# A change to a kernel

A Trainium2 kernel in raw Bass. Each change is traced through the code before it is run; then its result is given, and at the end why.

## The inputs

From the reference program:

~~~python
kernel_name = 'mk_gnn_preln_d4_gnn_r8_ff2d4a'
~~~

The reference program's inputs, by name, type and shape:

~~~text
x: float32 [6250, 128]
src: int32 [100000]
dst: int32 [100000]
edge_attr_32: float32 [100000, 32]
edge_attr_4: float32 [100000, 4]
edge_weight: float32 [100000]
edge_weight_n2: float32 [100000]
L0_gnn_ln_gamma: float32 [128]
L0_gnn_ln_beta: float32 [128]
L0_gnn_W_in: float32 [128, 128]
L0_gnn_b_in: float32 [128]
L0_gnn_W_u: float32 [128, 8]
L0_gnn_b_u: float32 [8]
L0_gnn_W_v: float32 [128, 8]
L0_gnn_W_ff: float32 [128, 128]
L0_gnn_b_ff: float32 [128]
L1_gnn_W: float32 [128, 128]
L1_gnn_b: float32 [128]
L1_gnn_gamma: float32 [128]
L1_gnn_beta: float32 [128]
L2_gnn_W1: float32 [128, 128]
L2_gnn_as1: float32 [128]
L2_gnn_ad1: float32 [128]
L2_gnn_b1: float32 [128]
L2_gnn_W2: float32 [128, 128]
L2_gnn_as2: float32 [128]
L2_gnn_ad2: float32 [128]
L2_gnn_b2: float32 [128]
L3_gnn_rad_W1: float32 [32, 128]
L3_gnn_rad_b1: float32 [128]
L3_gnn_rad_W2: float32 [128, 128]
L3_gnn_rad_b2: float32 [128]
L3_gnn_sph_W1: float32 [4, 128]
L3_gnn_sph_b1: float32 [128]
L3_gnn_sph_W2: float32 [128, 128]
L3_gnn_sph_b2: float32 [128]
L3_gnn_Wq: float32 [4, 32, 32]
L3_gnn_Wk: float32 [4, 32, 32]
L3_gnn_Wv: float32 [4, 32, 32]
~~~

## The kernel

This version passes the check below. Parts that the changes do not touch are left out, as marked.

~~~python
from contextlib import ExitStack
import numpy as np
import concourse.bass as bass
from concourse import mybir
F32 = mybir.dt.float32
BF16 = mybir.dt.bfloat16
I32 = mybir.dt.int32
ALU = mybir.AluOpType
ACT = mybir.ActivationFunctionType
AX = mybir.AxisListType
N = 6250
E = 100000
D = 128
NT = 49
NB = 49
KB = 16
EB = 2048
EP = NB * EB
NP = NT * 128
TAIL = N - (NT - 1) * 128
BIG = 1.0e30
NOWHERE = 1000000
GROUPS = [(4 * g, min(4, NT - 4 * g)) for g in range(13)]
class Plan:
    def __init__(self, nc, ctx, name):
        self.nc, self.ctx, self.name = nc, ctx, name
        self.queues = {k: [] for k in ("sync", "gpsimd", "scalar", "vector", "tensor")}
        self.sems, self.counts, self.seen = {}, {}, {}
    def sem(self, key):
        if key not in self.sems:
            self.sems[key] = self.ctx.enter_context(self.nc.semaphore(f"{self.name}_{key}"))
            self.counts[key] = 0
        return self.sems[key]
    def _waits(self, eng, after):
        out, last = [], {}
# ... lines 36 to 38 left out
        for key, value in last.items():
            if self.seen.get((eng, key), 0) < value:
                self.seen[(eng, key)] = value
                out.append((self.sem(key), value))
        return out
    def op(self, eng, fn, after=()):
        sem = self.sem(eng)
        waits = self._waits(eng, after)
        self.counts[eng] += 1
        def emit(e):
            for s, v in waits:
                e.wait_ge(s, v)
            fn(e).then_inc(sem, 1)
        self.queues[eng].append(emit)
        return (eng, self.counts[eng])
    def dma(self, eng, slot, fn, after=()):
        sem = self.sem(slot)
        waits = self._waits(eng, after)
        self.counts[slot] += 16
        def emit(e):
            for s, v in waits:
                e.wait_ge(s, v)
            fn(e).then_inc(sem, 16)
        self.queues[eng].append(emit)
        return (slot, self.counts[slot])
    def raw(self, eng, fn, after=()):
        waits = self._waits(eng, after)
        def emit(e):
            for s, v in waits:
                e.wait_ge(s, v)
            fn(e)
        self.queues[eng].append(emit)
    def finish(self):
        for key, value in self.counts.items():
            if key not in self.queues:
                self.raw("sync", lambda e: None, [(key, value)])
        with self.nc.Block() as block:
            for eng, queue in self.queues.items():
                def run(e, queue=queue):
                    for emit in queue:
                        emit(e)
                on = {"sync": block.sync, "gpsimd": block.gpsimd, "scalar": block.scalar,
                      "vector": block.vector, "tensor": block.tensor}
                on[eng](run)
# ... lines 83 to 86 left out
        self.nc, self.ctx, self.io = nc, ctx, io
        sb = self.sb
        self.x = sb("x_res", [128, NT, 128])
        self.ident = sb("ident", [128, 128])
        self.iota = sb("iota", [128, 128])
        self.jt = sb("jt", [128, NT])
        self.tb = sb("tb", [128, NT])
        self.t0 = sb("t0", [1, NB + 1], I32)
        self.dinv = sb("dinv", [128, NT])
        self.srcS = sb("srcS", [128, NB * KB], I32)
        self.dstS = sb("dstS", [128, NB, KB])
# ... lines 98 to 103 left out
        self.sums = [self.dram(f"sums{r}", (NP + 128, D)) for r in range(4)]
        self.gfr = self.dram("gfr", (2, NB, 128))
    def dram(self, name, shape, dt=F32):
        return self.nc.dram_tensor(name, shape, dt, kind="Internal").ap()
    def sb(self, name, shape, dt=F32, ctx=None):
        return (ctx or self.ctx).enter_context(self.nc.sbuf_tensor(name, shape, dt))
    def ps(self, name, shape, ctx):
        return ctx.enter_context(self.nc.psum_tensor(name, shape, F32))
def setup(net):
    nc, io = net.nc, net.io
    with ExitStack() as ctx:
# ... lines 115 to 119 left out
        raw = net.sb("su_raw", [128, NB, KB], I32, ctx=ctx)
# ... lines 121 to 152 left out
def masks(net, ctx):
    m = {k: net.sb("m_" + k, [128, NB, KB], ctx=ctx) for k in ("MF", "MB", "FM", "LM", "isl")}
    nc = net.nc
    with ExitStack() as c2:
# ... lines 157 to 172 left out
        t1 = p.op("tensor", lambda e: e.matmul(pa[:], sh[:], net.dstS[:, :, KB - 1], start=True, stop=True), [g1])
        t2 = p.op("tensor", lambda e: e.matmul(pb[:], sh2[:], net.dstS[:, :, 0], start=True, stop=True), [g2])
# ... lines 175 to 177 left out
        v2 = p.op("vector", lambda e: e.tensor_copy(nxt[:, :, 0:KB - 1], net.dstS[:, :, 1:KB]))
        v3 = p.op("vector", lambda e: e.tensor_scalar(prev[:, :, 0], pa[:], sen[:, 0:1], None, ALU.add), [t1, s2])
# ... lines 180 to 200 left out
        p.finish()
    return m
def layernorm(net, p, src, c2, name, after):
# ... lines 204 to 212 left out
    r = p.op("vector", lambda e: e.reciprocal(rs[:], rs[:]), [s])
    n = p.op("vector", lambda e: e.scalar_tensor_tensor(nb[:], mv[:, :, 0], -1.0, rs[:], ALU.mult, ALU.mult), [r])
    return rs, nb, n
def nodes(net, kind, dinv=None):
    nc, io = net.nc, net.io
    nm = f"n{kind}"
    H = {0: 8, 1: 0, 2: 1, 3: 1, 4: 0}[kind]
    W = {0: 136, 1: 128, 2: 129, 3: 129, 4: 128}[kind]
    tab = net.tabs[str(kind)]
    with ExitStack() as c2:
# ... lines 223 to 228 left out
        ready = []
        if kind == 0:
            Wm, k = load("W", [128, 128], io["L0_gnn_W_in"]); ready.append(k)
            Wa = net.sb(nm + "Wa", [128, 16], ctx=c2)
            ready.append(p.dma("sync", "w_a", lambda e: e.dma_start(Wa[:, 0:8], io["L0_gnn_W_u"])))
            ready.append(p.dma("sync", "w_a", lambda e: e.dma_start(Wa[:, 8:16], io["L0_gnn_W_v"])))
            gam, k = load("gam", [128, 1], col(io["L0_gnn_ln_gamma"])); ready.append(k)
            bet, k = load("bet", [128, 1], col(io["L0_gnn_ln_beta"])); ready.append(k)
            bcol, k = load("bcol", [128, 1], col(io["L0_gnn_b_in"])); ready.append(k)
            brow, k = load("brow", [128, 128], row_bcast(io["L0_gnn_b_in"], 128)); ready.append(k)
            burow, k = load("burow", [128, 8], row_bcast(io["L0_gnn_b_u"], 128)); ready.append(k)
        elif kind == 1:
            Wm, k = load("W", [128, 128], io["L1_gnn_W"]); ready.append(k)
        elif kind in (2, 3):
            s = str(kind - 1)
            Wm, k = load("W", [128, 128], io["L2_gnn_W" + s]); ready.append(k)
            Wa = net.sb(nm + "Wa", [128, 2], ctx=c2)
            ready.append(p.dma("sync", "w_a", lambda e: e.dma_start(Wa[:, 0:1], col(io["L2_gnn_as" + s]))))
            ready.append(p.dma("sync", "w_a", lambda e: e.dma_start(Wa[:, 1:2], col(io["L2_gnn_ad" + s]))))
        else:
            Wm = net.sb(nm + "W", [128, 384], ctx=c2)
            z = p.op("vector", lambda e: e.memset(Wm[:], 0.0))
            for j, w in enumerate(("Wq", "Wk", "Wv")):
                for h in range(4):
                    ready.append(p.dma("sync", "w_q", lambda e, j=j, w=w, h=h: e.dma_start(
                        Wm[32 * h:32 * h + 32, 128 * j + 32 * h:128 * j + 32 * h + 32], io["L3_gnn_" + w][h]), [z]))
        hn = net.sb(nm + "hn", [128, NT, 128], ctx=c2)
        if kind == 3:
            hsrc, hready = net.aux[:].rearrange("p (t c) -> p t c", c=128), [None] * NT
        else:
            rs, nb, n0 = layernorm(net, p, net.x, c2, nm + "l", ())
            hready = [p.op("scalar", lambda e, t=t: e.activation(hn[:, t, :], net.x[:, t, :], ACT.Relu, bias=nb[:, t:t + 1], scale=rs[:, t:t + 1]), [n0]) for t in range(NT)]
            if kind == 0:
                rs2, nb2, n2 = layernorm(net, p, hn, c2, nm + "m", [[x] for x in hready])
                hready = [p.op("scalar", lambda e, t=t: e.activation(hn[:, t, :], hn[:, t, :], ACT.Identity, bias=nb2[:, t:t + 1], scale=rs2[:, t:t + 1]), [n2]) for t in range(NT)]
            hsrc = hn
        hT = net.sb(nm + "hT", [128, 2, 512], ctx=c2)
        gT = net.sb(nm + "gT", [128, 2, 512], ctx=c2)
        TB = net.sb(nm + "TB", [128, 2, 4, W], ctx=c2)
        P1 = [net.ps(f"{nm}P1{i}", [128, 4, 128], c2) for i in range(2)]
        P2 = net.ps(nm + "P2", [128, 512], c2) if H else None
# ... lines 270 to 276 stand in the diff
        hTfree, gTfree = [None, None], [None, None]
        n3 = 0
        sv = net.sv if H else None
        def group(g, t0, nt):
            nonlocal free2, free4, n3
            s = g % 2
            for j in range(nt):
                a = p.op("tensor", lambda e, j=j: e.transpose(P1[s][:, j, :], hsrc[:, t0 + j, :], net.ident[:]), [hready[t0 + j], free1[s]])
            L = nt * 128
            if kind == 0:
                ev = p.op("vector", lambda e: e.tensor_scalar(hT[:, s, 0:L], P1[s][:, 0:nt, :].rearrange("p a b -> p (a b)"), gam[:], bet[:], ALU.mult, ALU.add), [a, hTfree[s]] + ready)
            else:
                ev = p.op("vector", lambda e: e.tensor_copy(hT[:, s, 0:L], P1[s][:, 0:nt, :].rearrange("p a b -> p (a b)")), [a, hTfree[s]])
            free1[s] = ev
            if H:
                a = p.op("tensor", lambda e: e.matmul(P2[:, 0:L], Wm[:], hT[:, s, 0:L], start=True, stop=True), [ev, free2] + ready)
                if kind == 0:
                    e2 = p.op("scalar", lambda e: e.activation(gT[:, s, 0:L], P2[:, 0:L], ACT.Identity, bias=bcol[:]), [a, gTfree[s]] + ready)
                else:
                    e2 = p.op("scalar", lambda e: e.copy(gT[:, s, 0:L], P2[:, 0:L]), [a, gTfree[s]])
                free2 = e2
            fin = []
            if kind == 4:
                for j in range(nt):
                    b = n3 % 3
                    n3 += 1
                    a = p.op("tensor", lambda e, b=b, j=j: e.matmul(P3[b][:, 0:384], hT[:, s, 128 * j:128 * j + 128], Wm[:], start=True, stop=True), [ev, *(free3[b] or []), *ready])
                    eng = "scalar" if j % 2 else "vector"
                    def out(to, b, lo, hi, eng=eng):
                        return lambda e: (e.copy if eng == "scalar" else e.tensor_copy)(to, P3[b][:, lo:hi])
                    c = p.op(eng, out(TB[:, s, j, :], b, 0, 128), [a, stored[s]])
                    d = p.op(eng, out(net.kv[:, (t0 + j) * 256:(t0 + j + 1) * 256], b, 128, 384))
# ... lines 309 to 311 left out
            else:
                b = n3 % 3
                n3 += 1
                for j in range(nt):
                    a = p.op("tensor", lambda e, j=j, b=b: e.matmul(P3[b][:, 128 * j:128 * j + 128], hT[:, s, 128 * j:128 * j + 128], Wm[:], start=True, stop=True), [ev, free3[b]] + ready)
                hTfree[s] = a
                src = P3[b][:, 0:L].rearrange("p (a c) -> p a c", c=128)
                if kind == 0:
                    c = p.op("vector", lambda e, src=src: e.tensor_tensor(TB[:, s, 0:nt, 0:128], src, brow[:].rearrange("p (a c) -> p a c", a=1).broadcast_to([128, nt, 128]), ALU.add), [a, stored[s]])
                elif kind == 1:
                    for j in range(nt):
                        c = p.op("vector", lambda e, b=b, j=j: e.tensor_scalar(TB[:, s, j, 0:128], P3[b][:, 128 * j:128 * j + 128], net.dinv[:, t0 + j:t0 + j + 1], None, ALU.mult), [a, stored[s]])
                    fin.append(p.op("scalar", lambda e: e.copy(accv[:, t0:t0 + nt, 0:128], TB[:, s, 0:nt, 0:128]), [c]))
                else:
                    c = p.op("vector", lambda e, src=src: e.tensor_copy(TB[:, s, 0:nt, 0:128], src), [a, stored[s]])
                    fin.append(p.op("scalar", lambda e: e.copy(accv[:, t0:t0 + nt, 0:128], TB[:, s, 0:nt, 0:128]), [c]))
                free3[b] = c
                fin.append(c)
                if H:
# ... lines 331 to 333 left out
                    if kind == 0:
                        c = p.op("vector", lambda e: e.tensor_tensor(TB[:, s, 0:nt, 128:136], P4[:, 0:nt, 0:8], burow[:].rearrange("p (a c) -> p a c", a=1).broadcast_to([128, nt, 8]), ALU.add), [a])
                    else:
                        c = p.op("vector", lambda e: e.tensor_copy(TB[:, s, 0:nt, 128:129], P4[:, 0:nt, 0:1]), [a])
                    d = p.op("vector", lambda e: e.tensor_copy(sv[:, t0:t0 + nt, 0:H], P4[:, 0:nt, H:2 * H]), [a])
                    free4 = d
                    fin += [c, d]
                    if kind != 0:
                        d = p.op("vector", lambda e: e.tensor_tensor(accv[:, t0:t0 + nt, 129:130], TB[:, s, 0:nt, 128:129], sv[:, t0:t0 + nt, 0:1], ALU.add), [d])
                        d = p.op("vector", lambda e: e.scalar_tensor_tensor(accv[:, t0:t0 + nt, 129], accv[:, t0:t0 + nt, 129], 0.2, accv[:, t0:t0 + nt, 129], ALU.mult, ALU.max), [d])
                        fin.append(d)
            st = p.dma("sync", f"tab{s}", lambda e: e.dma_start(tab[t0 * 128:(t0 + nt) * 128, :].rearrange("(t q) c -> q t c", q=128), TB[:, s, 0:nt, :]), fin)
            stored[s] = st
        for g, (t0, nt) in enumerate(GROUPS):
            group(g, t0, nt)
        if kind == 0:
            p.op("vector", lambda e: e.memset(net.acc[:], 0.0))
            z = p.counts["vector"]
            p.op("vector", lambda e: e.memset(accv[:, :, 136:144], -BIG), [("vector", z)])
        if kind in (2, 3):
            p.op("vector", lambda e: e.memset(accv[:, :, 128:129], 1.0))
        p.finish()
def steps(e, t0, b, regs):
    if "hi" not in regs:
        regs["lo"] = e.value_load(t0[0:1, b:b + 1], min_val=0, max_val=NT - 1)
    else:
        regs["lo"] = regs["hi"]
    regs["hi"] = e.value_load(t0[0:1, b + 1:b + 2], min_val=0, max_val=NT - 1)
    return regs["lo"], regs["hi"]
def edges(net, kind, m=None):
    nc = net.nc
# ... lines 365 to 574 stand in the diff
        rd = net.sb(nm + "rd", [128, NT, H], ctx=c2)
        r2 = net.sb(nm + "r2", [128, NT, H], ctx=c2)
        bias = net.sb(nm + "b", [128, 128], ctx=c2)
        bname = {0: "L0_gnn_b_ff", 2: "L2_gnn_b1", 3: "L2_gnn_b2"}[kind]
        lb = p.dma("sync", "b", lambda e: e.dma_start(bias[:], row_bcast(io[bname], 128)))
        v = p.op("vector", lambda e: e.tensor_scalar(r2[:], A[:, :, 128:128 + H], 0.0, None, ALU.is_equal))
        v = p.op("vector", lambda e: e.tensor_tensor(rd[:], r2[:], A[:, :, 128:128 + H], ALU.add), [v])
        v = p.op("vector", lambda e: e.reciprocal(rd[:], rd[:]), [v])
        if kind != 0:
            o = net.sb(nm + "o", [128, NT, 128], ctx=c2)
            for t in range(NT):
                p.op("vector", lambda e, t=t: e.scalar_tensor_tensor(o[:, t, :], A[:, t, 0:128], rd[:, t, :], bias[:], ALU.mult, ALU.add), [v, lb])
            last = ("vector", p.counts["vector"])
            if kind == 2:
                p.op("scalar", lambda e: e.activation(net.aux[:], o[:].rearrange("p t c -> p (t c)"), ACT.Relu), [last])
            else:
                p.op("vector", lambda e: e.tensor_tensor(net.x[:], net.x[:], o[:], ALU.add), [last])
            p.finish()
            return
        Wf = net.sb(nm + "Wf", [128, 128], ctx=c2)
        lw = p.dma("sync", "w", lambda e: e.dma_start(Wf[:], io["L0_gnn_W_ff"]))
        o = net.sb(nm + "o", [128, 3, 128], ctx=c2)
        oT = net.sb(nm + "oT", [128, 3, 128], ctx=c2)
        P1 = [net.ps(f"{nm}p{i}", [128, 128], c2) for i in range(3)]
        P2 = [net.ps(f"{nm}q{i}", [128, 128], c2) for i in range(3)]
        dg = net.sb(nm + "dg", [128, NT], ctx=c2)
        c = p.op("vector", lambda e: e.tensor_scalar(dg[:], A[:, :, W - 1], 1.0, None, ALU.add))
        c = p.op("scalar", lambda e: e.activation(dg[:], dg[:], ACT.Sqrt), [c])
        p.op("vector", lambda e: e.reciprocal(net.dinv[:], dg[:]), [c])
        xb = None
        for t in range(NT):
            xb = p.op("gpsimd", lambda e, t=t: e.tensor_tensor(net.x[:, t, :], net.x[:, t, :], bias[:], ALU.add), [lb])
        free = [[None] * 3 for _ in range(3)]
        free3 = [None] * 3
        for t in range(NT):
            s = t % 3
            a = p.op("vector", lambda e, t=t, s=s: e.tensor_tensor(o[:, s, :].rearrange("p (d h) -> p d h", h=8), A[:, t, 0:128].rearrange("p (d h) -> p d h", h=8), rd[:, t:t + 1, :].broadcast_to([128, 16, 8]), ALU.mult), [v, free[0][s]])
            b = p.op("tensor", lambda e, s=s: e.transpose(P1[s][:], o[:, s, :], net.ident[:]), [a, free[1][s]])
            free[0][s] = b
            c = p.op("scalar", lambda e, s=s: e.copy(oT[:, s, :], P1[s][:]), [b, free[2][s]])
            free[1][s] = c
            d = p.op("tensor", lambda e, s=s: e.matmul(P2[s][:], oT[:, s, :], Wf[:], start=True, stop=True), [c, lw, free3[s]])
            free[2][s] = d
            f = p.op("vector", lambda e, t=t, s=s: e.tensor_tensor(net.x[:, t, :], net.x[:, t, :], P2[s][:], ALU.add), [d, xb])
            free3[s] = f
        p.finish()
def final_conv(net):
    nc, io = net.nc, net.io
    A = net.acc[:, 0:NT * 128].rearrange("p (t c) -> p t c", t=NT)
    with ExitStack() as c2:
        p = Plan(nc, net.ctx, "f1")
# ... lines 626 to 635 left out
        o = p.op("vector", lambda e: e.tensor_scalar(cm[:], net.jt[:, 0:1], float(TAIL), None, ALU.is_lt), [o])
        o = p.op("vector", lambda e: e.tensor_scalar(ones[:, 1, :], ones[:, 0, :], cm[:], None, ALU.mult), [o])
        for t in range(NT):
            a = p.op("vector", lambda e, t=t: e.scalar_tensor_tensor(A[:, t, :], A[:, t, :], net.dinv[:, t:t + 1], rows[:, 0, :], ALU.mult, ALU.add), [lb])
            q = p.op("tensor", lambda e, t=t: e.matmul(PM[:], ones[:, int(t == NT - 1), :], A[:, t, :], start=(t == 0), stop=(t == NT - 1)), [a, o])
        v = p.op("vector", lambda e: e.tensor_scalar(mean[:], PM[:], 1.0 / N, None, ALU.mult), [q])
        for t in range(NT):
            a = p.op("vector", lambda e, t=t: e.tensor_tensor(A[:, t, :], A[:, t, :], mean[:], ALU.subtract), [v])
# ... lines 644 to 652 left out
def pairs(net):
    nc, io = net.nc, net.io
    nm = "pr"
    R, RA, KH, EH, NH = 3, 4, 8, 1024, 98
    tab = net.tabs["4"]
    with ExitStack() as c2:
        p = Plan(nc, net.ctx, nm)
        sb = lambda n, s, dt=F32: net.sb(nm + n, s, dt, ctx=c2)
# ... lines 661 to 663 left out
        G = [sb(f"G{i}", [128, KH, 128]) for i in range(R)]
        MSG = sb("MSG", [128, KH, 128])
        OUT = [sb(f"OUT{i}", [128, KH, 128]) for i in range(2)]
        EQ = [sb(f"EQ{i}", [128, KH, 128]) for i in range(2)]
        ST = sb("ST", [128, EH])
        DR = [sb(f"DR{i}", [128, EH], I32) for i in range(2)]
        SR = [sb(f"SR{i}", [128, EH], I32) for i in range(2)]
        EA = [sb(f"EA{i}", [36, EH]) for i in range(2)]
# ... lines 672 to 677 left out
        zb = sb("zb", [128, 512], BF16)
# ... lines 679 to 687 left out
        dum = sb("dum", [128, 1])
        PQ = net.ps(nm + "PQ", [128, KH, 256], c2)
        PH = [net.ps(f"{nm}PH{i}", [128, 512], c2) for i in range(2)]
        PW = net.ps(nm + "PW", [128, 512], c2)
        PS = net.ps(nm + "PS", [128, 4, 128], c2)
        xv, xp = p.sem("expv"), p.sem("expp")
        for k in ("expv", "expp"):
            del p.counts[k]
        with ExitStack() as c3:
# ... lines 697 to 699 left out
            def turn(ready, out, last):
                for j in range(7):
                    q = p.op("tensor", lambda e, j=j: e.transpose(PH[0][:, 0:112], rf[:, j, :], net.ident[0:112, 0:112]), [ready, last])
                    last = p.op("vector", lambda e, j=j: e.tensor_copy(out[:, 112 * j:112 * j + 112], PH[0][:, 0:112]), [q])
# ... lines 704 to 709 left out
            v2 = p.op("vector", lambda e: e.memset(rg[:], 0.0))
# ... lines 711 to 722 left out
        ready = [p.dma("scalar", "w", lambda e: e.dma_start(w1[0:32, :], io["L3_gnn_rad_W1"])),
# ... lines 724 to 731 left out
        z1 = p.op("vector", lambda e: e.tensor_scalar(trash[:], net.jt[:, 0:1], float(NP), None, ALU.add), [v])
        lo_ = p.op("gpsimd", lambda e: e.affine_select(out=low[:], in_=one[:], compare_op=ALU.is_gt, fill=0.0, base=0, pattern=[[-1, 128]], channel_multiplier=1), [z1])
        p.raw("tensor", lambda e: e.sem_inc(xp, 1))
        regs = {k: {} for k in ("vector", "tensor")}
        gfree, gtok, rtok, etok = [None] * R, {}, {}, {}
        rfree, eafree = [None, None], [None, None]
        scat = {}
        def gather(b, after=()):
            s = b % R
            for k in range(KH):
                gtok[b] = p.dma("gpsimd", f"g{s}", lambda e, k=k: e.indirect_dma_start(
                    G[s][:, k, :], None, tab, bass.IndirectOffsetOnAxis(srcC[:, b * KH + k:b * KH + k + 1], 0)), [gfree[s], *after])
# ... lines 744 to 756 left out
        for b in range(NH):
            g, sr, dr, ea, out, eq, ix = G[b % R], SR[b % 2], DR[b % 2], EA[b % 2], OUT[b % 2], EQ[b % 2], idx[b % 3]
# ... lines 759 to 762 left out
            def expand_v(e, b=b, dr=dr):
                lo, hi = regs["vector"]["lo"], regs["vector"]["hi"]
                with e.Fori(lo, hi + 1) as t:
                    e.wait_ge(xp, t + (b + 1))
                    e.tensor_scalar(ST[:], dr[:], net.jt[:, bass.ds(t, 1)], None, ALU.is_equal).then_inc(xv, 1)
            def expand_p(e, b=b):
                lo, hi = regs["tensor"]["lo"], regs["tensor"]["hi"]
                with e.Fori(lo, hi + 1) as t:
                    e.wait_ge(xv, t + (b + 1))
                    for k in range(KH):
                        i = e.matmul(PQ[:, k, :], ST[:, k * 128:k * 128 + 128], net.kv[:, bass.ds(t * 256, 256)], start=False, stop=False, skip_group_check=True)
                    i.then_inc(xp, 1)
# ... lines 775 to 782 left out
            sc = srcF[:, b * KH:b * KH + KH]
# ... lines 784 to 787 left out
            p.raw("vector", lambda e, b=b: e.wait_ge(xp, regs["vector"]["hi"] + (b + 2)))
# ... lines 789 to 831 left out
        last = [(f"s{r}", p.counts[f"s{r}"]) for r in range(RA)]
        L = [G[0], G[1], G[2], OUT[0]]
        done = ("vector", p.counts["vector"])
        lf = [None] * RA
        for t0 in range(0, NT, 8):
# ... lines 837 to 846 left out
        net = Net(nc, ctx, io)
# ... lines 848 to 851 left out
            net.acc = net.sb("acc", [128, NT * 146], ctx=c2)
# ... lines 853 to 864 left out
        net.kv = net.sb("kv", [128, NT * 256])
# ... lines 866 to 873 left out
def kernel(**inputs):
# ... lines 875 to 883 left out
    for n, a in arrays.items():
        maps[f"in_{n}"] = a
        io[n] = nc.dram_tensor(f"in_{n}", a.shape, _mybir.dt.from_np(a.dtype), kind="ExternalInput").ap()
    io["out"] = nc.dram_tensor("out_x", (N, D), _mybir.dt.float32, kind="ExternalOutput").ap()
# ... lines 888 to 890 left out
~~~

## The check

Each version is built for the chip and then run in the instruction-level simulator with its race detector on. The run must end, and the outputs must be finite and agree with the reference within bounds. A version can fail by a data race, a semaphore race, a deadlock, NaN or inf, wrong values, a read of memory that it has not written, or a refusal by the build. The simulator fills memory that was never written with NaN and refuses most reads of bytes that still belong to an earlier tile.

## Change 1, to the kernel above

~~~diff
--- before.py
+++ after.py
@@ -270,7 +270,7 @@
         P3 = [net.ps(f"{nm}P3{i}", [128, 512], c2) for i in range(3)]
         P4 = net.ps(nm + "P4", [128, 4, 16], c2) if H else None
         w = 2 * H
-        accv = None if kind == 4 else net.acc[:, 0:NT * (128 + 2 * H + 2 if H else 128)].rearrange("p (t c) -> p t c", t=NT)
+        accv = None if kind == 4 else net.acc[:, 0:NT * {0: 146, 1: 128, 2: 130, 3: 130}[kind]].rearrange("p (t c) -> p t c", t=NT)
         stored = [None, None]
         free1, free3 = [None, None], [None, None, None]
         free2 = free4 = None
@@ -365,210 +365,276 @@
     nm = f"e{kind}"
     H = {0: 8, 1: 0, 2: 1, 3: 1}[kind]
     WT = {0: 136, 1: 128, 2: 129, 3: 129}[kind]
-    W = 128 + 2 * H + 2 if H else 128
-    R = 3 if H else 4
+    W = {0: 146, 1: 128, 2: 130, 3: 130}[kind]
+    R = {0: 3, 1: 4, 2: 4, 3: 4}[kind]
     tab = net.tabs[str(kind)]
     with ExitStack() as c2:
         p = Plan(nc, net.ctx, nm)
-        G = [net.sb(f"{nm}G{i}", [128, KB, WT], ctx=c2) for i in range(R)]
+        G = [net.sb(f"{nm}G{i}", [128, KB, max(WT, W) if H < 8 else WT], ctx=c2) for i in range(R)]
         S = net.sb(nm + "S", [128, KB, 128], ctx=c2)
         dl = net.sb(nm + "dl", [128, KB], ctx=c2)
         PA = net.ps(nm + "PA", [128, W], c2)
+        PS = net.sb(nm + "PS", [128, W], ctx=c2)
         dum = net.sb(nm + "dum", [128, 1], ctx=c2)
-        sa, sp_, sc = p.sem("aggv"), p.sem("aggp"), p.sem("aggs")
+        sa, sp, sc = p.sem("aggv"), p.sem("aggp"), p.sem("aggs")
         for k in ("aggv", "aggp", "aggs"):
             del p.counts[k]
-        KA = 1 + KB + {0: 1, 1: 8, 8: 10}[H]
+        P1N = {0: 0, 1: 9, 8: 6}[H]
+        P2N = {0: 1, 1: 2, 8: 4}[H]
+        KA = P1N + 1 + KB + P2N
+        CA = 2 if H else 1
+        z0 = p.op("vector", lambda e: e.memset(PS[:], 0.0))
         if H:
-            MSG = [net.sb(f"{nm}M{i}", [128, KB, W], ctx=c2) for i in range(2)]
             ST = net.sb(nm + "ST", [128, EB], ctx=c2)
             DR = [net.sb(f"{nm}DR{i}", [128, EB], I32, ctx=c2) for i in range(2)]
             GR = [net.sb(f"{nm}GR{i}", [H, 2, 128], ctx=c2) for i in range(2)]
             zb = net.sb(nm + "zb", [128, 128], BF16, ctx=c2)
-            EH = net.sb(nm + "EH", [128, H, KB], ctx=c2)
-            FF = net.sb(nm + "FF", [128, H, KB], ctx=c2)
-            BB = net.sb(nm + "BB", [128, H, KB], ctx=c2)
-            T1 = net.sb(nm + "T1", [128, H, KB], ctx=c2)
-            T2 = net.sb(nm + "T2", [128, H, KB], ctx=c2)
-            MFH = net.sb(nm + "MFH", [128, H, KB], ctx=c2)
-            MBH = net.sb(nm + "MBH", [128, H, KB], ctx=c2)
+            EH, FF, BB, T1, T2 = [net.sb(nm + x, [128, H, KB], ctx=c2) for x in ("EH", "FF", "BB", "T1", "T2")]
             RF = net.sb(nm + "RF", [H, 129], ctx=c2)
             RB = net.sb(nm + "RB", [H, 129], ctx=c2)
-            sm = net.sb(nm + "sm", [128, 4 * H + 4], ctx=c2)
+            sm = net.sb(nm + "sm", [128, 16 + 4 * H], ctx=c2)
             ac = net.sb(nm + "ac", [128, 2 * H], ctx=c2)
-            tmp = net.sb(nm + "tmp", [128, 136], ctx=c2)
             PX = net.ps(nm + "PX", [128, KB, H], c2)
             PT = [net.ps(f"{nm}PT{i}", [H, 128], c2) for i in range(2)]
             PC = net.ps(nm + "PC", [128, 2, H], c2)
             xv, xp = p.sem("expv"), p.sem("expp")
             del p.counts["expv"], p.counts["expp"]
             z1 = p.op("vector", lambda e: e.memset(zb[:], 0.0))
-            for i in range(2):
-                p.op("vector", lambda e, i=i: e.memset(MSG[i][:, :, W - 1:W], 1.0))
             z2 = p.op("vector", lambda e: e.memset(RF[:, 0:1], -BIG))
             z2 = p.op("vector", lambda e: e.memset(RB[:, 128:129], -BIG))
             p.raw("tensor", lambda e: e.sem_inc(xp, 1))
-        regs = {k: {} for k in ("vector", "tensor", "scalar")}
-        gfree = [None] * R
-        drfree = [None, None]
-        msgfree = [None, None]
-        gtok = {}
-        drtok = {}
+        if H == 8:
+            MSG = [net.sb(f"{nm}M{i}", [128, KB, W], ctx=c2) for i in range(2)]
+            MFH, MBH = [net.sb(nm + x, [128, H, KB], ctx=c2) for x in ("MFH", "MBH")]
+            tmp = net.sb(nm + "tmp", [128, 136], ctx=c2)
+            for i in range(2):
+                z2 = p.op("vector", lambda e, i=i: e.memset(MSG[i][:, :, W - 1:W], 1.0))
+        if H == 1:
+            EX = [net.sb(f"{nm}EX{i}", [128, KB], ctx=c2) for i in range(2)]
+        p.raw("tensor", lambda e: e.sem_inc(sp, KB))
+        p.raw("scalar", lambda e: e.sem_inc(sc, 1), [z0])
+        hi = {k: {} for k in ("vector", "tensor", "scalar")}
+        gfree, drfree = [None] * R, [None, None]
+        gtok, drtok, ready, rhs, scale = {}, {}, {}, {}, {}
+        last = {"scan": None, "EH": None}
         def gather(b):
             s = b % R
             for k in range(KB):
                 gtok[b] = p.dma("gpsimd", f"g{s}", lambda e, k=k: e.indirect_dma_start(
-                    G[s][:, k, :], None, tab, bass.IndirectOffsetOnAxis(net.srcS[:, b * KB + k:b * KB + k + 1], 0)), [gfree[s]])
+                    G[s][:, k, 0:WT], None, tab, bass.IndirectOffsetOnAxis(net.srcS[:, b * KB + k:b * KB + k + 1], 0)), [gfree[s]])
         def load_rows(b):
             s = b % 2
             drtok[b] = [p.dma("sync", f"dr{s}", lambda e: e.dma_start(DR[s][:], row_bcast(net.dstp[b * EB:(b + 1) * EB], 128)), [drfree[s]]),
                         p.dma("sync", f"gr{s}", lambda e: e.dma_start(GR[s][:], bass.AP(net.gfr.tensor, net.gfr.offset + b * 128, [[0, H], [NB * 128, 2], [1, 128]])), [drfree[s]])]
+        def load_tile(b):
+            for q in ("vector", "tensor", "scalar"):
+                def emit(e, q=q):
+                    hi[q][b] = e.value_load(net.t0[0:1, b:b + 1], min_val=0, max_val=NT - 1)
+                p.raw(q, emit)
+        def released(b):
+            p.raw("vector", lambda e: e.wait_ge(sp, (hi["vector"][b + 1] + (b + 1)) * KB + KB))
+            d = p.op("vector", lambda e: e.memset(dum[:], 0.0))
+            if H < 8:
+                gfree[b % R] = d
+                if b + R < NB:
+                    gather(b + R)
+            return d
+        def weights(b):
+            g, dr, gr = G[b % R], DR[b % 2], GR[b % 2]
+            p.op("tensor", lambda e: e.matmul(PX[:].rearrange("p k h -> p (k h)"), zb[:], zb[:, 0:KB * H], start=True, stop=False, skip_group_check=True), [z1, last["EH"]])
+            def expand_v(e):
+                with e.Fori(hi["vector"][b], hi["vector"][b + 1] + 1) as t:
+                    e.wait_ge(xp, t + (b + 1))
+                    e.tensor_scalar(ST[:], dr[:], net.jt[:, bass.ds(t, 1)], None, ALU.is_equal).then_inc(xv, 1)
+            def expand_p(e):
+                with e.Fori(hi["tensor"][b], hi["tensor"][b + 1] + 1) as t:
+                    e.wait_ge(xv, t + (b + 1))
+                    for k in range(KB):
+                        i = e.matmul(PX[:, k, :], ST[:, k:EB:KB], net.svf[:, bass.ds(t * 8, H)], start=False, stop=False, skip_group_check=True)
+                    i.then_inc(xp, 1)
+            p.raw("vector", expand_v, [drtok[b][0]])
+            p.raw("tensor", expand_p)
+            free = released(b - 2) if b >= 2 else None
+            p.raw("vector", lambda e: e.wait_ge(xp, hi["vector"][b + 1] + (b + 2)))
+            mk = None
+            if H > 1:
+                p.op("scalar", lambda e: e.copy(MFH[:], m["MF"][:, b:b + 1, :].broadcast_to([128, H, KB])), [last["scan"]])
+                mk = p.op("scalar", lambda e: e.copy(MBH[:], m["MB"][:, b:b + 1, :].broadcast_to([128, H, KB])))
+                mf, mb = MFH[:].rearrange("p h k -> p (h k)"), MBH[:].rearrange("p h k -> p (h k)")
+            else:
+                mf, mb = m["MF"][:, b, :], m["MB"][:, b, :]
+            v = p.op("vector", lambda e: e.tensor_tensor(EH[:], g[:, :, 128:128 + H].rearrange("p k h -> p h k"), PX[:].rearrange("p k h -> p h k"), ALU.add), [gtok[b]])
+            last["EH"] = v
+            v = p.op("vector", lambda e: e.scalar_tensor_tensor(EH[:], EH[:], 0.2, EH[:], ALU.mult, ALU.max), [v])
+            def fl(t):
+                return t[:].rearrange("p h k -> p (h k)")
+            f1 = p.op("vector", lambda e: e.tensor_tensor_scan(fl(FF), mf, fl(EH), -BIG, ALU.add, ALU.max), [v, mk])
+            f2 = p.op("vector", lambda e: e.tensor_tensor_scan(fl(BB)[:, ::-1], mb[:, ::-1], fl(EH)[:, ::-1], -BIG, ALU.add, ALU.max), [v, mk])
+            last["scan"] = f2
+            t1 = p.op("tensor", lambda e: e.matmul(PT[0][:], FF[:, :, KB - 1], net.ident[:], start=True, stop=True), [f1])
+            t2 = p.op("tensor", lambda e: e.matmul(PT[1][:], BB[:, :, 0], net.ident[:], start=True, stop=True), [f2])
+            r1 = p.op("vector", lambda e: e.tensor_tensor_scan(RF[:, 1:129], gr[:, 0, :], PT[0][:], -BIG, ALU.add, ALU.max), [t1, z2, drtok[b][1]])
+            r2 = p.op("vector", lambda e: e.tensor_tensor_scan(RB[:, 0:128][:, ::-1], gr[:, 1, :][:, ::-1], PT[1][:, ::-1], -BIG, ALU.add, ALU.max), [t2])
+            drfree[b % 2] = r2
+            p.op("tensor", lambda e: e.matmul(PC[:, 0, :], RF[:, 0:128], net.ident[0:H, 0:H], start=True, stop=True), [r1])
+            c_ = p.op("tensor", lambda e: e.matmul(PC[:, 1, :], RB[:, 1:129], net.ident[0:H, 0:H], start=True, stop=True), [r2])
+            if H == 1:
+                v = p.op("vector", lambda e: e.scalar_tensor_tensor(T1[:, 0, :], m["FM"][:, b, :], PC[:, 0, :], FF[:, 0, :], ALU.add, ALU.max), [c_])
+                v = p.op("vector", lambda e: e.scalar_tensor_tensor(T2[:, 0, :], m["LM"][:, b, :], PC[:, 1, :], BB[:, 0, :], ALU.add, ALU.max), [c_])
+            else:
+                v = p.op("vector", lambda e: e.tensor_tensor(T1[:], m["FM"][:, b:b + 1, :].broadcast_to([128, H, KB]), PC[:, 0, :].rearrange("p (h o) -> p h o", o=1).broadcast_to([128, H, KB]), ALU.add), [c_])
+                w = p.op("vector", lambda e: e.tensor_tensor(T2[:], m["LM"][:, b:b + 1, :].broadcast_to([128, H, KB]), PC[:, 1, :].rearrange("p (h o) -> p h o", o=1).broadcast_to([128, H, KB]), ALU.add), [c_])
+                v = p.op("vector", lambda e: e.tensor_tensor(T1[:], T1[:], FF[:], ALU.max), [v])
+                v = p.op("vector", lambda e: e.tensor_tensor(T2[:], T2[:], BB[:], ALU.max), [w])
+            v = p.op("vector", lambda e: e.tensor_tensor(T1[:], T1[:], T2[:], ALU.max), [v])
+            v = p.op("vector", lambda e: e.tensor_tensor(T2[:], EH[:], T1[:], ALU.subtract), [v])
+            if H == 1:
+                x = EX[b % 2]
+                ex = p.op("scalar", lambda e: e.activation(x[:], T2[:, 0, :], ACT.Exp), [v])
+                p.op("vector", lambda e: e.memset(g[:, :, 128:129], 1.0))
+                v = p.op("vector", lambda e: e.tensor_copy(g[:, :, 129], T1[:, 0, :]))
+                p.raw("vector", lambda e: None, [ex])
+                ready[b], rhs[b], scale[b] = [v, ex], [g[:, k, 0:W] for k in range(KB)], x
+            else:
+                M = MSG[b % 2]
+                ex = p.op("scalar", lambda e: e.activation(M[:, :, 128:128 + H], T2[:].rearrange("p h k -> p k h"), ACT.Exp), [v])
+                il = p.op("scalar", lambda e: e.copy(M[:, :, 128 + 2 * H], m["isl"][:, b, :]))
+                p.op("vector", lambda e: e.tensor_tensor(M[:, :, 128 + H:128 + 2 * H], T1[:].rearrange("p h k -> p k h"), m["isl"][:, b, :].rearrange("p (k o) -> p k o", o=1).broadcast_to([128, KB, H]), ALU.mult))
+                v = p.op("vector", lambda e: e.tensor_tensor(
+                    M[:, :, 0:128].rearrange("p k (d h) -> p k d h", h=H), g[:, :, 0:128].rearrange("p k (d h) -> p k d h", h=H),
+                    M[:, :, 128:128 + H].rearrange("p k (o h) -> p k o h", o=1).broadcast_to([128, KB, 128 // H, H]), ALU.mult), [ex, il])
+                gfree[b % R] = v
+                if b + R < NB:
+                    gather(b + R)
+                ready[b], rhs[b], scale[b] = [v], [M[:, k, :] for k in range(KB)], None
+            if b + 2 < NB:
+                load_rows(b + 2)
+        def merge_1(e, i, n, at):
+            e.wait_ge(sc, i * CA + 1)
+            def done(ins, wait=True):
+                n[0] += 1
+                ins.then_inc(sa, 1)
+                if wait:
+                    e.wait_ge(sa, i * KA + n[0])
+            if not H:
+                return
+            Am = net.acc[:, bass.ds(at * W + 128 + H, H)]
+            Mb, mx, d1, d2 = [sm[:, 16 + H * q:16 + H * q + H] for q in range(4)]
+            d12 = sm[:, 16 + 2 * H:16 + 4 * H]
+            if H == 8:
+                done(e.tensor_scalar(sm[:, 0:1], PS[:, 144:145], -1.0, BIG, ALU.add, ALU.mult))
+                done(e.tensor_scalar(Mb, PS[:, 136:144], sm[:, 0:1], None, ALU.add))
+            else:
+                done(e.tensor_scalar(sm[:, 0:1], PS[:, 128:129], 0.0, None, ALU.is_equal))
+                done(e.tensor_tensor(sm[:, 1:2], PS[:, 128:129], sm[:, 0:1], ALU.add))
+                done(e.reciprocal(sm[:, 2:3], sm[:, 1:2]))
+                done(e.tensor_tensor(sm[:, 3:4], PS[:, 129:130], sm[:, 2:3], ALU.mult))
+                done(e.scalar_tensor_tensor(Mb, sm[:, 0:1], -BIG, sm[:, 3:4], ALU.mult, ALU.add))
+            done(e.tensor_tensor(mx, Am, Mb, ALU.max))
+            done(e.tensor_tensor(d1, Am, mx, ALU.subtract), False)
+            done(e.tensor_tensor(d2, Mb, mx, ALU.subtract), False)
+            done(e.tensor_scalar(Am, mx, 1.0, None, ALU.mult), False)
+            assert n[0] == P1N
+        def merge_2(e, i, n, at):
+            def done(ins, wait=True):
+                n[0] += 1
+                ins.then_inc(sa, 1)
+                if wait:
+                    e.wait_ge(sa, i * KA + n[0])
+            if not H:
+                A = net.acc[:, bass.ds(at * W, W)]
+                done(e.tensor_tensor(A, A, PS[:], ALU.add), False)
+                return
+            e.wait_ge(sc, i * CA + 2)
+            An = net.acc[:, bass.ds(at * W, 128 + H)]
+            if H > 1:
+                An3 = An.rearrange("p (d h) -> p d h", h=H)
+                nh = 128 // H + 1
+                done(e.tensor_tensor(An3, An3, ac[:, 0:H].rearrange("p (o h) -> p o h", o=1).broadcast_to([128, nh, H]), ALU.mult), False)
+                done(e.tensor_tensor(tmp[:].rearrange("p (d h) -> p d h", h=H), PS[:, 0:128 + H].rearrange("p (d h) -> p d h", h=H), ac[:, H:2 * H].rearrange("p (o h) -> p o h", o=1).broadcast_to([128, nh, H]), ALU.mult))
+                done(e.tensor_tensor(An, An, tmp[:], ALU.add), False)
+                Ac = net.acc[:, bass.ds(at * W + W - 1, 1)]
+                done(e.tensor_tensor(Ac, Ac, PS[:, W - 1:W], ALU.add), False)
+            else:
+                done(e.tensor_scalar(An, An, ac[:, 0:1], None, ALU.mult))
+                done(e.scalar_tensor_tensor(An, PS[:, 0:129], ac[:, 1:2], An, ALU.mult, ALU.add), False)
+        def merge_exp(e, i):
+            e.wait_ge(sa, i * KA + (P1N - 1))
+            e.activation(ac[:], sm[:, 16 + 2 * H:16 + 4 * H], ACT.Exp).then_inc(sc, 1)
+        def sums(b):
+            def agg_v(e):
+                lo, up = hi["vector"][b], hi["vector"][b + 1]
+                with e.Fori(lo, up + 1) as t:
+                    i, n = t + b, [0]
+                    at = nc.s_assert_within(e.snap(t - (t > lo)), 0, NT - 1, skip_runtime_bounds_check_because="t > lo implies t >= 1")
+                    merge_1(e, i, n, at)
+                    e.tensor_scalar(dl[:], net.dstS[:, b, :], net.tb[:, bass.ds(t, 1)], None, ALU.subtract).then_inc(sa, 1)
+                    e.wait_ge(sa, i * KA + (P1N + 1))
+                    for k in range(KB):
+                        if k % 4 == 0:
+                            e.wait_ge(sp, i * KB + (k + 4))
+                        if scale[b] is None:
+                            x = e.tensor_scalar(S[:, k, :], net.iota[:], dl[:, k:k + 1], None, ALU.is_equal)
+                        else:
+                            x = e.tensor_scalar(S[:, k, :], net.iota[:], dl[:, k:k + 1], scale[b][:, k:k + 1], ALU.is_equal, ALU.mult)
+                        x.then_inc(sa, 1)
+                    n[0] += 1 + KB
+                    merge_2(e, i, n, at)
+                    assert n[0] == KA, n
+            def agg_p(e):
+                with e.Fori(hi["tensor"][b], hi["tensor"][b + 1] + 1) as t:
+                    i = t + b
+                    e.wait_ge(sc, i * CA + 1)
+                    for k in range(KB):
+                        if k % 4 == 0:
+                            e.wait_ge(sa, i * KA + (P1N + 1 + k + 4))
+                        e.matmul(PA[:], S[:, k, :], rhs[b][k], start=(k == 0), stop=(k == KB - 1)).then_inc(sp, 1)
+            def agg_s(e):
+                with e.Fori(hi["scalar"][b], hi["scalar"][b + 1] + 1) as t:
+                    i = t + b
+                    if H:
+                        merge_exp(e, i)
+                    e.wait_ge(sa, i * KA + KA)
+                    e.wait_ge(sp, i * KB + 2 * KB)
+                    e.copy(PS[:], PA[:]).then_inc(sc, 1)
+            p.raw("vector", agg_v, ready[b])
+            p.raw("tensor", agg_p, ready[b])
+            p.raw("scalar", agg_s)
         for b in range(min(R, NB)):
             gather(b)
         if H:
             load_rows(0)
             load_rows(1)
+        load_tile(0)
+        load_tile(1)
+        if H:
+            weights(0)
         for b in range(NB):
-            g = G[b % R]
-            for q in ("vector", "tensor") + (("scalar",) if H else ()):
-                p.raw(q, lambda e, q=q, b=b: steps(e, net.t0, b, regs[q]))
+            if b + 2 <= NB:
+                load_tile(b + 2) if b + 2 <= NB else None
             if H:
-                dr, gr, M = DR[b % 2], GR[b % 2], MSG[b % 2]
-                zz = p.op("tensor", lambda e: e.matmul(PX[:].rearrange("p k h -> p (k h)"), zb[:], zb[:, 0:KB * H], start=True, stop=False, skip_group_check=True), [z1, msgfree[(b + 1) % 2]])
-                def expand_v(e, b=b, dr=dr):
-                    lo, hi = regs["vector"]["lo"], regs["vector"]["hi"]
-                    with e.Fori(lo, hi + 1) as t:
-                        e.wait_ge(xp, t + (b + 1))
-                        e.tensor_scalar(ST[:], dr[:], net.jt[:, bass.ds(t, 1)], None, ALU.is_equal).then_inc(xv, 1)
-                def expand_p(e, b=b):
-                    lo, hi = regs["tensor"]["lo"], regs["tensor"]["hi"]
-                    with e.Fori(lo, hi + 1) as t:
-                        e.wait_ge(xv, t + (b + 1))
-                        for k in range(KB):
-                            i = e.matmul(PX[:, k, :], ST[:, k:EB:KB], net.svf[:, bass.ds(t * 8, H)], start=False, stop=False, skip_group_check=True)
-                        i.then_inc(xp, 1)
-                p.raw("vector", expand_v, [drtok[b][0]])
-                p.raw("tensor", expand_p)
-                p.raw("vector", lambda e, b=b: e.wait_ge(xp, regs["vector"]["hi"] + (b + 2)))
-                if H > 1:
-                    p.op("scalar", lambda e, b=b: e.copy(MFH[:], m["MF"][:, b:b + 1, :].broadcast_to([128, H, KB])), [msgfree[(b + 1) % 2]])
-                    mk = p.op("scalar", lambda e, b=b: e.copy(MBH[:], m["MB"][:, b:b + 1, :].broadcast_to([128, H, KB])))
-                    mf, mb = MFH[:].rearrange("p h k -> p (h k)"), MBH[:].rearrange("p h k -> p (h k)")
-                else:
-                    mk = None
-                    mf, mb = m["MF"][:, b, :], m["MB"][:, b, :]
-                v = p.op("vector", lambda e, g=g: e.tensor_tensor(EH[:], g[:, :, 128:128 + H].rearrange("p k h -> p h k"), PX[:].rearrange("p k h -> p h k"), ALU.add), [gtok[b]])
-                v = p.op("vector", lambda e: e.scalar_tensor_tensor(EH[:], EH[:], 0.2, EH[:], ALU.mult, ALU.max), [v])
-                def fl(t):
-                    return t[:].rearrange("p h k -> p (h k)")
-                f1 = p.op("vector", lambda e, mf=mf: e.tensor_tensor_scan(fl(FF), mf, fl(EH), -BIG, ALU.add, ALU.max), [v, mk])
-                f2 = p.op("vector", lambda e, mb=mb: e.tensor_tensor_scan(fl(BB)[:, ::-1], mb[:, ::-1], fl(EH)[:, ::-1], -BIG, ALU.add, ALU.max), [v, mk])
-                t1 = p.op("tensor", lambda e: e.matmul(PT[0][:], FF[:, :, KB - 1], net.ident[:], start=True, stop=True), [f1])
-                t2 = p.op("tensor", lambda e: e.matmul(PT[1][:], BB[:, :, 0], net.ident[:], start=True, stop=True), [f2])
-                r1 = p.op("vector", lambda e, gr=gr: e.tensor_tensor_scan(RF[:, 1:129], gr[:, 0, :], PT[0][:], -BIG, ALU.add, ALU.max), [t1, z2, drtok[b][1]])
-                r2 = p.op("vector", lambda e, gr=gr: e.tensor_tensor_scan(RB[:, 0:128][:, ::-1], gr[:, 1, :][:, ::-1], PT[1][:, ::-1], -BIG, ALU.add, ALU.max), [t2])
-                drfree[b % 2] = r2
-                c1 = p.op("tensor", lambda e: e.matmul(PC[:, 0, :], RF[:, 0:128], net.ident[0:H, 0:H], start=True, stop=True), [r1])
-                c_ = p.op("tensor", lambda e: e.matmul(PC[:, 1, :], RB[:, 1:129], net.ident[0:H, 0:H], start=True, stop=True), [r2])
-                v = p.op("vector", lambda e, b=b: e.tensor_tensor(T1[:], m["FM"][:, b:b + 1, :].broadcast_to([128, H, KB]), PC[:, 0, :].rearrange("p (h o) -> p h o", o=1).broadcast_to([128, H, KB]), ALU.add), [c_])
-                v = p.op("vector", lambda e, b=b: e.tensor_tensor(T2[:], m["LM"][:, b:b + 1, :].broadcast_to([128, H, KB]), PC[:, 1, :].rearrange("p (h o) -> p h o", o=1).broadcast_to([128, H, KB]), ALU.add), [c_])
-                v = p.op("vector", lambda e: e.tensor_tensor(T1[:], T1[:], FF[:], ALU.max), [v])
-                v2 = p.op("vector", lambda e: e.tensor_tensor(T2[:], T2[:], BB[:], ALU.max), [v])
-                v = p.op("vector", lambda e: e.tensor_tensor(T1[:], T1[:], T2[:], ALU.max), [v2])
-                v3 = p.op("vector", lambda e: e.tensor_tensor(T2[:], EH[:], T1[:], ALU.subtract), [v])
-                ex = p.op("scalar", lambda e, M=M: e.activation(M[:, :, 128:128 + H], T2[:].rearrange("p h k -> p k h"), ACT.Exp), [v3])
-                il = p.op("scalar", lambda e, M=M, b=b: e.copy(M[:, :, 128 + 2 * H], m["isl"][:, b, :]))
-                p.op("vector", lambda e, M=M, b=b: e.tensor_tensor(M[:, :, 128 + H:128 + 2 * H], T1[:].rearrange("p h k -> p k h"), m["isl"][:, b, :].rearrange("p (k o) -> p k o", o=1).broadcast_to([128, KB, H]), ALU.mult))
-                if H > 1:
-                    mm = p.op("vector", lambda e, M=M, g=g: e.tensor_tensor(
-                        M[:, :, 0:128].rearrange("p k (d h) -> p k d h", h=H), g[:, :, 0:128].rearrange("p k (d h) -> p k d h", h=H),
-                        M[:, :, 128:128 + H].rearrange("p k (o h) -> p k o h", o=1).broadcast_to([128, KB, 128 // H, H]), ALU.mult), [ex, il])
-                else:
-                    mm = p.op("vector", lambda e, M=M, g=g: e.tensor_tensor(
-                        M[:, :, 0:128], g[:, :, 0:128], M[:, :, 128:129].broadcast_to([128, KB, 128]), ALU.mult), [ex, il])
-                gfree[b % R] = mm
-                rhs = [M[:, k, :] for k in range(KB)]
-                if b + R < NB:
-                    gather(b + R)
-                if b + 2 < NB:
-                    load_rows(b + 2)
-                ready = [mm]
+                if b + 1 < NB:
+                    weights(b + 1)
             else:
-                rhs = [g[:, k, :] for k in range(KB)]
-                ready = [gtok[b]]
-            def agg_v(e, b=b):
-                lo, hi = regs["vector"]["lo"], regs["vector"]["hi"]
-                with e.Fori(lo, hi + 1) as t:
-                    i = t + b
-                    n = [0]
-                    def done(ins, wait=True):
-                        n[0] += 1
-                        ins.then_inc(sa, 1)
-                        if wait:
-                            e.wait_ge(sa, i * KA + n[0])
-                    done(e.tensor_scalar(dl[:], net.dstS[:, b, :], net.tb[:, bass.ds(t, 1)], None, ALU.subtract))
-                    for k in range(KB):
-                        done(e.tensor_scalar(S[:, k, :], net.iota[:], dl[:, k:k + 1], None, ALU.is_equal), False)
-                    A = net.acc[:, bass.ds(t * W, W)]
-                    e.wait_ge(sp_, i + 1)
-                    if not H:
-                        done(e.tensor_tensor(A, A, PA[:], ALU.add), False)
-                    else:
-                        mo = 128 + H
-                        done(e.tensor_scalar(sm[:, 0:1], PA[:, mo + H:mo + H + 1], -1.0, BIG, ALU.add, ALU.mult))
-                        done(e.tensor_scalar(sm[:, 4:4 + H], PA[:, mo:mo + H], sm[:, 0:1], None, ALU.add))
-                        Am = net.acc[:, bass.ds(t * W + mo, H)]
-                        done(e.tensor_tensor(sm[:, 4 + H:4 + 2 * H], Am, sm[:, 4:4 + H], ALU.max))
-                        done(e.tensor_tensor(sm[:, 4 + 2 * H:4 + 3 * H], Am, sm[:, 4 + H:4 + 2 * H], ALU.subtract), False)
-                        done(e.tensor_tensor(sm[:, 4 + 3 * H:4 + 4 * H], sm[:, 4:4 + H], sm[:, 4 + H:4 + 2 * H], ALU.subtract))
-                        done(e.tensor_scalar(Am, sm[:, 4 + H:4 + 2 * H], 1.0, None, ALU.mult), False)
-                        e.wait_ge(sc, i + 1)
-                        nh = 128 // H + 1
-                        An = net.acc[:, bass.ds(t * W, 128 + H)]
-                        if H > 1:
-                            An3 = An.rearrange("p (d h) -> p d h", h=H)
-                            done(e.tensor_tensor(An3, An3, ac[:, 0:H].rearrange("p (o h) -> p o h", o=1).broadcast_to([128, nh, H]), ALU.mult), False)
-                            done(e.tensor_tensor(tmp[:].rearrange("p (d h) -> p d h", h=H), PA[:, 0:128 + H].rearrange("p (d h) -> p d h", h=H), ac[:, H:2 * H].rearrange("p (o h) -> p o h", o=1).broadcast_to([128, nh, H]), ALU.mult))
-                            done(e.tensor_tensor(An, An, tmp[:], ALU.add), False)
-                        else:
-                            done(e.tensor_scalar(An, An, ac[:, 0:1], None, ALU.mult))
-                            done(e.scalar_tensor_tensor(An, PA[:, 0:129], ac[:, 1:2], An, ALU.mult, ALU.add), False)
-                        Ac = net.acc[:, bass.ds(t * W + W - 1, 1)]
-                        if kind == 0:
-                            done(e.tensor_tensor(Ac, Ac, PA[:, W - 1:W], ALU.add), False)
-                    assert n[0] == KA, (n[0], KA)
-                    e.wait_ge(sa, i * KA + KA)
-            def agg_p(e, b=b, rhs=rhs):
-                lo, hi = regs["tensor"]["lo"], regs["tensor"]["hi"]
-                with e.Fori(lo, hi + 1) as t:
-                    i = t + b
-                    for k in range(KB):
-                        e.wait_ge(sa, i * KA + (2 + k))
-                        ins = e.matmul(PA[:], S[:, k, :], rhs[k], start=(k == 0), stop=(k == KB - 1))
-                    ins.then_inc(sp_, 1)
-            def agg_s(e, b=b):
-                lo, hi = regs["scalar"]["lo"], regs["scalar"]["hi"]
-                with e.Fori(lo, hi + 1) as t:
-                    i = t + b
-                    e.wait_ge(sa, i * KA + (1 + KB + 5))
-                    e.activation(ac[:], sm[:, 4 + 2 * H:4 + 4 * H], ACT.Exp).then_inc(sc, 1)
-            p.raw("vector", agg_v)
-            p.raw("tensor", agg_p, ready)
-            if H:
-                p.raw("scalar", agg_s)
-            d = p.op("vector", lambda e: e.memset(dum[:], 0.0))
-            if H:
-                msgfree[b % 2] = d
-            else:
-                gfree[b % R] = d
-                if b + R < NB:
-                    gather(b + R)
+                if b >= 1:
+                    released(b - 1) if b + R - 1 < NB else None
+                ready[b], rhs[b], scale[b] = [gtok[b]], [G[b % R][:, k, 0:W] for k in range(KB)], None
+            sums(b)
+        steps = NB + NT - 1
+        n = [0]
+        p.raw("vector", lambda e: merge_1(e, steps, n, NT - 1))
+        if H:
+            p.raw("scalar", lambda e: merge_exp(e, steps))
+        def finish(e):
+            n2 = [P1N]
+            merge_2(e, steps, n2, NT - 1)
+        p.raw("vector", finish)
         p.finish()
 def final_attention(net, kind):
     nc, io = net.nc, net.io
     nm = f"f{kind}"
     H = 8 if kind == 0 else 1
-    W = 128 + 2 * H + 2
+    W = 146 if kind == 0 else 130
     A = net.acc[:, 0:NT * W].rearrange("p (t c) -> p t c", t=NT)
     with ExitStack() as c2:
         p = Plan(nc, net.ctx, nm)
~~~

### Trace

1. Hunks in order.
 - `nodes`: the `accv` row width becomes 146/128/130/130 (132 before for kinds 2 and 3).
 - `edges` header: W and R come from dicts. G is widened to W when H<8 and sliced `0:WT` in `gather`. `PS` is a new SBUF copy of the PSUM tensor `PA`.
 - `edges` counts: P1N, P2N, KA and CA. Semaphores `sp` and `sc` start with preset increments of KB and 1.
 - `weights(b)`: the softmax part, moved one block ahead of `sums`. For H=1, MSG is gone; S is scaled by EX, and G columns 128 and 129 are overwritten.
 - `merge_1`/`merge_2`/`merge_exp`/`sums`: each iteration merges the previous iteration's PS. A tail merge follows the loop.
 - `final_attention`: W becomes 146 or 130.

2. Widths. Kind 0: 128+8+8+1+1=146, with `isl` at 144 and the constant one at 145. Kinds 2 and 3: column 128 is the sum and 129 the max; `nodes` puts 1.0 and the self score there. `bass.ds(at * W + 128 + H, H)` is 129 for H=1. `final_attention` reads 128:129 with the same W. `final_conv` keeps 128. The widths agree.

3. Increment counts. H=8: `merge_1` makes 2+1+3=6=P1N and `merge_2` 4, so KA=6+1+16+4=27. H=1: 5+4=9 and 2, KA=28. H=0: 0 and 1, KA=18. Both asserts hold.

4. Iteration index. `i = t + b` runs without gaps, since the next block starts at the previous `hi`. With 49 tiles and 49 blocks, the last is 48+48=96, and `steps`=97 is next. `at` is lo on a block's first trip, where the preceding iteration also used tile lo; otherwise it is t-1. That names the tile whose sums PS holds.

5. `sc` by hand, CA=2. i=0: the preset 1 meets `i * CA + 1`. That preset waits on z0, so PS is zero and finished. After exp and copy of i=0, sc=3, which is what i=1 needs. `merge_2` needs 2i+2, the exp of i. i=96 needs 193 and 194; the tail needs 195 and 196, and its own `merge_exp` supplies the last. For H=0 each copy adds one.

6. `sp`. Preset 16; `e.wait_ge(sp, i * KB + (k + 4))` at i=0 asks for 4 to 16 and passes. At i=1 it asks for 20 to 32: exactly matmuls 0..k+3 of i=0, so S slots k..k+3 are free. The copy asks for 32 at i=0, which is all 16 matmuls. On the tensor side, `P1N + 1 + k + 4` covers the same four S writes, and the `sc` wait keeps the start=True matmul off PA until the copy has read it.

7. PS and `ac` reuse. The copy waits `i * KA + KA`, after merge_2's last read of PS. exp waits `P1N - 1`, which is d2 and so also d1, on a FIFO engine; mx, Mb and the rest waited before. `ac` is rewritten only after the previous iteration's merge_2, since that threshold lies above `i * KA`. `sm` is rewritten after exp, through merge_2's wait.

8. Same-engine vector hazards. The end-of-loop wait on KA is gone. Could the next `Am` or `An` read be stale? The next merge starts with `e.wait_ge(sc, ...)`, whose copy waited for the full KA, so acc has landed. `An3` and `tmp` are covered by tmp's wait before the add. The d1 read of Am precedes the Am write with only d2 between: write after read, with the next Vector op held to pipe drain by the Trainium skill's VectorE page; it warns about read-after-write, which this is not.

9. Do the zero first merge and empty rows give NaN? H=8: PS[144]=0 gives Mb=-BIG; acc is -BIG too, differences 0, and 0 is added. H=1: sm0=1, denominator 1, Mb=-BIG; exp gives 0 for the new part. Both finite.

10. Is the weighted mean for H=1 the max? T1 is the block's segment max, equal for all edges of one destination, because the forward and backward scans with carries cover the run. PS[129]/PS[128] is therefore T1, up to rounding, and the largest weight is 1, so the sum is nonzero. Features times S scaled by EX match the former message product. `tensor_scalar` takes two [128,1] fp32 SBUF scalars, which is legal. The PSUM pointer scalar PC is likewise readable by VectorE.

11. G contents. Columns 0:129 come from the gather, which EH awaits through gtok. Column 128 is reset after EH was awaited, and 129 is written by the copy whose token is v. The matmul waits v and ex. All 130 columns are written.

12. Releases. `released(b)` waits for 16 times the iterations through b, plus 16. H=1: weights(2) releases 0 and gathers 4; weights(46) releases 44 and gathers 48. H=0: b=1 gathers 4, b=45 gathers 48. H=8 gathers after the product, with R=3. MSG[b%2] and EX[b%2] are written by scalar after vector ops that follow `released(b - 2)`, so block b-2's matmuls and S builds are done.

13. Removed waits in `weights`. PX's zeroing used msgfree; now `last["EH"]` follows the read of PX. MFH waits for the last scan. T2 is protected because vector waits ex. PT and RF are ordered by the r1, r2 and c_ tokens of the previous block; PC's next matmul waits for the new block's r1 and FF's next scan for the new block's `v`, vector tokens later than the earlier vector reads.

14. Deadlock? Queue order for b=1 on vector, tensor and scalar alike is weights(2), then sums(1), with sums(0) before. `released(0)` needs only tensor's sums(0), whose S builds and earlier copies precede it. Inside an iteration, vector waits for exp, exp for d2, tensor for S, and copy for both. No cycle. `load_tile` fills indices 0..49; t0 has 50.

15. PSUM banks: PA is read by ScalarE while other tensors are worked on. Whether small tensors share a bank is an allocator matter not printed; `final_attention` already overlaps PE writes and scalar copies on six 512-byte PSUM tensors, so overlap on distinct tensors is accepted there.

16. Space. H=8 adds about 584+48 bytes. H=1 loses MSG (16640 bytes) and gains 8512 in G. No pressure arises.

17. Tail. `merge_1` and `merge_2` with NT-1 use plain integers; sa stands at 97·KA, and n2 starts at P1N, matching a tail without dl and S. The last acc write has no wait, yet `nodes` likewise ends with an unawaited memset of accv before its block closes and later code reads it, so the Block end orders this.

18. Remaining doubt: `e.snap(t - (t > lo))`, `s_assert_within`, and `hi` holding all 50 loaded values for each engine. Whether the builder accepts these is not printed, and nothing shown contradicts it. The riskiest new access is PS, written by ScalarE and read by VectorE one iteration later; `e.wait_ge(sa, i * KA + KA)` and `e.wait_ge(sc, i * CA + 1)` close it. The forecast is that the version will pass.

Verdict before the run: it passes the check (chance of passing: 79 in 100).

### Result

The version failed with a data race.

~~~text
RaceCondition: Single-core race (core 0)
WRITE(acc) without proper synchronization with prior op READ(acc) which is DVE instruction #329, but this WRITE is only synchronized with DVE instructions through #328.
Prior Instruction I-5666 : DVE TensorTensor wait:S[e0_aggv]>=R[DVE_tmp_5663] out=[dt.float32@e0sm_set+32:[[48, 128], [1, 8]]] in=[dt.float32@acc_set:R[DVE_tmp_5661][[7154, 128], [1, 8]], dt.float32@e0sm_set+24:[[48, 128], [1, 8]]] op=AluOpType.subtract  update:S[e0_aggv]++1
Current Instruction I-5668 : DVE TensorScalarPtr out=[dt.float32@acc_set:R[DVE_tmp_5661][[7154, 128], [1, 8]]] in=[dt.float32@e0sm_set+24:[[48, 128], [1, 8]], 1] op0=AluOpType.mult reverse0=False op1=AluOpType.bypass reverse1=False apply_transpose=False is_tensor_scalar_addr=False is_scalar_tensor_tensor=False is_tensor_tensor_scan=False negate_second_output=False  update:S[e0_aggv]++1
~~~

## Trying a fix

The message is for `e0`, in `merge_1`. DVE instruction #329, I-5666, is `d1`: it subtracts `mx` at `e0sm_set+24` from `Am` in `acc`. I-5668 is the `tensor_scalar` that writes `mx` over the same `Am`. The last wait, on `mx`, covers instructions through #328. Neither subtraction waits, so nothing orders the completed read before the write; step 8 saw this pair and took the drain as enough. The change turned the former waited second subtraction into `done(e.tensor_tensor(d2, Mb, mx, ALU.subtract), False)`. A repair must wait for `d1` before `Am` is written. A wait on `d2` restores the old order and covers `d1` too, since the count includes both. `merge_1` serves kinds 0, 2, 3 and the tail, so one line mends all.

~~~diff
--- before.py
+++ after.py
@@ -533,5 +533,5 @@
             done(e.tensor_tensor(mx, Am, Mb, ALU.max))
             done(e.tensor_tensor(d1, Am, mx, ALU.subtract), False)
-            done(e.tensor_tensor(d2, Mb, mx, ALU.subtract), False)
+            done(e.tensor_tensor(d2, Mb, mx, ALU.subtract))
             done(e.tensor_scalar(Am, mx, 1.0, None, ALU.mult), False)
             assert n[0] == P1N
~~~

The vector engine now waits for `i * KA + (P1N - 1)` before writing `Am`, so both subtractions have finished. `P1N` and `KA` stay the same, and the awaited increments come from instructions already issued, so no cycle arises. The other unwaited pairs touch disjoint columns or are closed by `tmp`, `dl` or the next `sc` wait. What remains is a hidden fault later in the edge loops or in the kinds not yet reached. Chance of passing: 82 in 100.

The patched version passed the check.

The run confirms that waiting on `d2` satisfies the race check, and that no second fault was hidden for this check; nothing was run on a chip. The patch cures the fault for the check by adding a real wait, not by quieting it.

## Why change 1 failed

The rule that decides the case comes from the message: a Vector compute instruction's write must be synchronized past an earlier Vector compute instruction's read of the same bytes, even though both are on one engine; queue order does not count. Before the change the second subtraction, into `sm[:, 4 + 3 * H:4 + 4 * H]`, waited, and its count included the first.

For a chip the argument is order: the Trainium skill's PSUM page calls VectorE's queue strict FIFO, and `d2` lies between the read and the write.

On a chip. Only the checker objects to this; by the code and the pages no harm to the result on a chip follows (not run).

The trace in hindsight. Step 8 went wrong. It found the exact pair, "The d1 read of Am precedes the Am write with only d2 between", and closed it with the pipe drain because the skill page's warning concerns read-after-write. That may serve for a chip, but it assumed that issue order also satisfies the race detector.

The printed diff showed the loss. The removed `done(e.tensor_tensor(sm[:, 4 + 3 * H:4 + 4 * H], ...))` had no `False`; its replacement, the `d2` line, has one. Step 13 looked for removed waits only in `weights`, and no step compared the `False` flags in the merge.

Step 16 miscounts: the old H=1 `MSG` had W=132, so two buffers took 2·16·132·4 = 16896 bytes, not 16640. The space conclusion stands.

To carry over. When a rewrite moves a chain of same-engine compute instructions with optional waits, compare each wait flag old against new, and under this race detector require, before a later overwrite of the same bytes, an explicit drain or a wait that covers the read, directly or through another engine's wait, even on one in-order queue.
